# Reordered prologue: the first row group's load, turn and evacuation overlap the edge-index preparation, with new start-up waits and memset order

A Trainium2 kernel in raw Bass, reviewed for correctness before it was run.

## The reference

~~~python
import numpy as np
import jax
import jax.numpy as jnp
def _softmax(x, axis=-1):
    return jax.nn.softmax(x, axis=axis)
def _gelu(x):
    return jax.nn.gelu(x, approximate=True)
def _silu(x):
    return jax.nn.silu(x)
def _sigmoid(x):
    return jax.nn.sigmoid(x)
def _layernorm(x, axis=-1, eps=1e-05):
    m = jnp.mean(x, axis=axis, keepdims=True)
    v = jnp.var(x, axis=axis, keepdims=True)
    return (x - m) / jnp.sqrt(v + eps)
def _scatter_add(tgt, idx, src, axis=0):
    return tgt.at[idx].add(src)
def _segment_sum(src, seg, n):
    return jax.ops.segment_sum(src, seg, n)
kernel_name = 'mk_gnn_resnorm_d1_gnn_r64_535133'
def setup_inputs(seed: int=0):
    np.random.seed(seed)
    _w = jnp.asarray
    def _rec_inputs():
        import jax
        import jax.numpy as jnp
        _gk = jax.random.key(seed)
        x = -0.0002117 + 1 * jax.random.normal(jax.random.fold_in(_gk, 1), (100000, 256), jnp.float32)
        src = jax.random.randint(jax.random.fold_in(_gk, 2), (25000,), 0, 100000, jnp.int32)
        dst = jax.random.randint(jax.random.fold_in(_gk, 3), (25000,), 0, 100000, jnp.int32)
        _o = jnp.argsort(dst, stable=True)
        src = src[_o]
        dst = dst[_o]
        return (x, src, dst)
    x, src, dst = _rec_inputs()
    def _L0_gnn_setup():
        import jax, jax.numpy as jnp
        import numpy as np
        N_NODES = 100000
        N_EDGES = 25000
        D_FEAT = 256
        HIDDEN = 256
        OUT = 256
        def _glorot(key, shape):
            fan_in, fan_out = shape
            lim = np.sqrt(6.0 / (fan_in + fan_out))
            return jax.random.uniform(key, shape, jnp.float32, -lim, lim)
        def _sage_conv(x, src, dst, W_l, b_l, W_r):
            msgs = x[src]
            agg = jax.ops.segment_sum(msgs, dst, num_segments=N_NODES)
            deg = jax.ops.segment_sum(jnp.ones((src.shape[0],), x.dtype), dst, num_segments=N_NODES)
            mean = agg / jnp.maximum(deg, 1.0)[:, None]
            return mean @ W_l + b_l + x @ W_r
        key = jax.random.key(seed)
        ks = jax.random.split(key, 8)
        x = jax.random.normal(ks[0], (N_NODES, D_FEAT), jnp.float32)
        edge_index = jax.random.randint(ks[1], (2, N_EDGES), 0, N_NODES, jnp.int64)
        return {'x': x, 'edge_index': edge_index, 'W1_l': _glorot(ks[2], (D_FEAT, HIDDEN)), 'b1': jnp.zeros((HIDDEN,), jnp.float32), 'W1_r': _glorot(ks[3], (D_FEAT, HIDDEN)), 'W2_l': _glorot(ks[4], (HIDDEN, HIDDEN)), 'b2': jnp.zeros((HIDDEN,), jnp.float32), 'W2_r': _glorot(ks[5], (HIDDEN, HIDDEN)), 'W3': _glorot(ks[6], (HIDDEN, OUT)), 'b3': jnp.zeros((OUT,), jnp.float32)}
    _L0_gnn_all = _L0_gnn_setup()
    _L0_gnn_in = {k: v for k, v in _L0_gnn_all.items() if k in ('W1_l', 'b1', 'W1_r', 'W2_l', 'b2', 'W2_r', 'W3', 'b3')}
    del _L0_gnn_all
    return {'x': x, 'src': src, 'dst': dst, 'L0_gnn_W1_l': _L0_gnn_in['W1_l'], 'L0_gnn_b1': _L0_gnn_in['b1'], 'L0_gnn_W1_r': _L0_gnn_in['W1_r'], 'L0_gnn_W2_l': _L0_gnn_in['W2_l'], 'L0_gnn_b2': _L0_gnn_in['b2'], 'L0_gnn_W2_r': _L0_gnn_in['W2_r'], 'L0_gnn_W3': _L0_gnn_in['W3'], 'L0_gnn_b3': _L0_gnn_in['b3']}
def reference(x, src, dst, L0_gnn_W1_l, L0_gnn_b1, L0_gnn_W1_r, L0_gnn_W2_l, L0_gnn_b2, L0_gnn_W2_r, L0_gnn_W3, L0_gnn_b3):
    import jax
    import jax.numpy as jnp
    def _L0_gnn_ref(x, edge_index, W1_l, b1, W1_r, W2_l, b2, W2_r, W3, b3):
        import jax, jax.numpy as jnp
        import numpy as np
        N_NODES = 100000
        N_EDGES = 25000
        D_FEAT = 256
        HIDDEN = 256
        OUT = 256
        def _glorot(key, shape):
            fan_in, fan_out = shape
            lim = np.sqrt(6.0 / (fan_in + fan_out))
            return jax.random.uniform(key, shape, jnp.float32, -lim, lim)
        def _sage_conv(x, src, dst, W_l, b_l, W_r):
            msgs = x[src]
            agg = jax.ops.segment_sum(msgs, dst, num_segments=N_NODES)
            deg = jax.ops.segment_sum(jnp.ones((src.shape[0],), x.dtype), dst, num_segments=N_NODES)
            mean = agg / jnp.maximum(deg, 1.0)[:, None]
            return mean @ W_l + b_l + x @ W_r
        src, dst = (edge_index[0], edge_index[1])
        h = jax.nn.relu(_sage_conv(x, src, dst, W1_l, b1, W1_r))
        h = jax.nn.relu(_sage_conv(h, src, dst, W2_l, b2, W2_r))
        return h @ W3 + b3
    edge_index = jnp.stack([src, dst])
    x = _layernorm(x + _L0_gnn_ref(x, edge_index, L0_gnn_W1_l, L0_gnn_b1, L0_gnn_W1_r, L0_gnn_W2_l, L0_gnn_b2, L0_gnn_W2_r, L0_gnn_W3, L0_gnn_b3), axis=-1)
    return x
_drawn_inputs = setup_inputs
def setup_inputs(seed=0):
    import zlib
    import numpy as np
    out = dict(_drawn_inputs(seed))
    spreads = {'L0_gnn_b1': (0.0, 0.1), 'L0_gnn_b2': (0.0, 0.1), 'L0_gnn_b3': (0.0, 0.1)}
    factors = {}
    for name, (base, spread) in spreads.items():
        noise = np.random.default_rng([zlib.crc32(name.encode()), seed]).standard_normal(out[name].shape)
        drawn = base * np.exp(spread * noise) if base else spread * noise
        out[name] = jnp.asarray(drawn.astype(out[name].dtype))
    for name, factor in factors.items():
        out[name] = (out[name] * factor).astype(out[name].dtype)
    return out
~~~

## The kernel before

This version passed the check below.

Parts that the change does not touch are left out, as marked.

~~~python
from contextlib import ExitStack
import concourse.bass as bass
from concourse import mybir
P = 128
S = 4
G = S * P
U = 4
EPS = 1e-5
FAR = 1 << 20
def build(nc, x, src, dst, W1_l, b1, W1_r, W2_l, b2, W2_r, W3, b3, out):
    f32, f32r, i32 = mybir.dt.float32, mybir.dt.float32r, mybir.dt.int32
    ALU, ACT = mybir.AluOpType, mybir.ActivationFunctionType
    N, D = x.shape
    E = src.shape[0]
    K = D // P
    NG = -(-N // G)
    NI = NG // U
    NE = -(-E // G)
    EP = NE * G
    NT = EP // P
    Q = EP // 256
    QF, QR = E // 256, E % 256
    assert NG == NI * U and NE == NI and NT == 2 * Q and N < FAR and QF == Q - 1 and D == 256
    HALF = NE
    MIDDLE = HALF // 2
    PEEL = 5
    X1R, X2R, X3, X1L, X2L = range(5)
    with ExitStack() as ctx:
        def sb(name, shape, dt=f32):
            return ctx.enter_context(nc.sbuf_tensor(name, shape, dt))
        def pb(name):
            return ctx.enter_context(nc.psum_tensor(name, [P, K, G], f32))
        def sem(name):
            return ctx.enter_context(nc.semaphore(name))
        h_tab = nc.dram_tensor("h_tab", [2 * EP, D], f32, kind="Internal").ap()
        xdb_tab = nc.dram_tensor("xdb_tab", [EP, D], f32, kind="Internal").ap()
        slot_tab = nc.dram_tensor("slot_tab", [N, 1], i32, kind="Internal").ap()
        seg_tab = nc.dram_tensor("seg_tab", [NE, 2, G], f32, kind="Internal").ap()
# ... lines 39 to 127 left out
        def after(eng, s, value):
            if not (isinstance(value, int) and value <= 0):
                eng.wait_ge(s, value)
        def rows(t, g):
            first = min(g * G, N - G) if isinstance(g, int) else g * G
            return t[bass.ds(first, G), :].rearrange("(p s) d -> p s d", s=S)
        def slots_of(t, j, start=0):
            first = j * G + start
            return t[bass.ds(first, G), :].rearrange("(s p) d -> p s d", p=P)
        def passes(eng, body):
            body(0, True, False)
# ... lines 139 to 144 left out
            with eng.Fori(0, (NE - PEEL - 2) // 4) as m:
                for n in range(4):
                    step(m * 4 + (PEEL + n), (PEEL + n) % 2, 2)
            for j in range(PEEL + (NE - PEEL - 2) // 4 * 4, NE):
                step(j, j % 2, min(NE - 1 - j, 2))
        def slot_use(j, parity, n=16):
            return n * ((j - parity) // 2 + 1) if isinstance(j, int) else (j - parity + 2) * (n // 2)
        def seg_of(b):
            return (seg[:, :, :].rearrange("p a g -> p (a g)"), src_h[:, :, :].rearrange("p s d -> p (s d)"))[b]
        block = ctx.enter_context(nc.Block())
        @block.sync
        def _(sp):
            for n, w in enumerate((W1_r, W2_r, W3, W1_l, W2_l)):
                sp.dma_start(w_raw[:, n], w.rearrange("(k p) n -> p k n", p=P)).then_inc(w_in, 16)
            for n, b in enumerate((b1, b2)):
                for k in range(K):
                    sp.dma_start(bias[:, n, k:k + 1], b[k * P:(k + 1) * P].rearrange("(p a) -> p a", a=1)).then_inc(b_in, 16)
            for row, b in ((b1_row, b1), (b3_row, b3)):
                sp.dma_start(row[:, :], b.rearrange("(a n) -> a n", a=1).to_broadcast([P, D])).then_inc(b_in, 16)
            for u in range(U):
                sp.dma_start(xn[:, u], rows(x, u)).then_inc(x_in[u], 16)
            sp.wait_ge(cleared, 4)
            sp.dma_start(slot_tab.rearrange("(p c) a -> p (c a)", p=125), fill[0:125, :]).then_inc(fill_out, 16)
            sp.wait_ge(prep, PREP_RDEG)
            for h in range(2):
                sp.dma_start(seg_tab[:, 0, h * 256:(h + 1) * 256], same[h:Q:2, :]).then_inc(seg_out, 16)
                sp.dma_start(seg_tab[:, 1, h * 256:(h + 1) * 256], rdeg[h:Q:2, :]).then_inc(seg_out, 16)
            sp.wait_ge(seg_out, 64)
            def store(g, b):
                sp.wait_ge(o_ok, g + 1)
                sp.dma_start(rows(out, g), o[:, b]).then_inc(y_out[b], 16)
            def edge_store(i, u):
                if u == 0:
                    sp.wait_ge(xdb_ok, i + 1)
# ... lines 179 to 182 left out
                if u == 3:
                    sp.wait_ge(dst_ok, (i + 1) * K)
                    sp.dma_start(slots_of(h_tab, i), dst_h[:, :, :]).then_inc(dst_out, 16)
            def body(i, first, last):
                for u in range(U):
                    g = i * U + u
                    if not first:
                        sp.wait_ge(xt_ps, (g - U + 1) * K)
                        sp.wait_ge(xb_ok, g - U + 1)
                        sp.dma_start(xn[:, u], rows(x, g)).then_inc(x_in[u], 16)
                    if not first:
                        store(g - U, u % 2)
                        edge_store(i - 1, u)
# ... lines 196 to 211 left out
            def load(j, b):
                after(sp, c_hd_ps, (j - 1) * K)
                sp.dma_start(xn[:, 2 + b], slots_of(h_tab, j)).then_inc(c_hd_in[b], 16)
                after(sp, c_mean_ok, j - 1)
                sp.dma_start(seg_of(b), seg_tab[bass.ds(j, 1), :, :].rearrange("j a g -> j (a g)").to_broadcast([P, 2 * G]))\
# ... lines 217 to 233 left out
            edge_passes(sp, step)
        @block.gpsimd
        def _(pool):
            staged = pool.alloc_register("staged")
            pool.reg_mov(staged, 1)
            def wait_staged():
                pool.wait_ge(stage_ok, pool.snap(staged, min_val=1, max_val=10 * NE))
                pool.reg_add(staged, staged, 1)
            nc.gpsimd.memset(e_int[:, 0], 0).then_inc(made, 1)
            nc.gpsimd.memset(e_int[:, 1:4], N).then_inc(made, 1)
            pool.wait_ge(made, 2)
            nc.gpsimd.memset(e_int[0:1, 2, 0:1], -1).then_inc(cleared, 1)
            nc.gpsimd.memset(fill, FAR).then_inc(cleared, 1)
            nc.gpsimd.memset(e_idx, 0.0).then_inc(cleared, 1)
            nc.gpsimd.memset(tr, 0.0).then_inc(cleared, 1)
            nc.gpsimd.memset(ones, 1.0).then_inc(cleared, 1)
            nc.gpsimd.memset(run[:, :, :], 0.0).then_inc(cleared, 1)
            nc.gpsimd.memset(eps[:, :], EPS).then_inc(cleared, 1)
            nc.gpsimd.memset(ident[:, :], 0.0).then_inc(made, 1)
            pool.wait_ge(made, 3)
            nc.gpsimd.affine_select(out=ident[:, :], in_=ident[:, :], compare_op=ALU.not_equal, fill=1.0,
                                    base=0, pattern=[[-1, P]], channel_multiplier=1).then_inc(cleared, 1)
            nc.gpsimd.iota(own[:, :], [[P, NT]], base=0, channel_multiplier=1).then_inc(cleared, 1)
            nc.gpsimd.iota(base[:, :], [[P, NT]], base=EP, channel_multiplier=1).then_inc(cleared, 1)
            pool.wait_ge(cleared, 10)
            pool.wait_ge(idx_ok, 6)
            pool.wait_ge(fill_out, 16)
            pool.wait_ge(b_in, 96)
            def gather(i, kind, ps, landed):
                after(pool, landed, 16 * S * i)
                after(pool, ps, i * K)
                if kind == 1:
                    after(pool, xdb_ok, i)
                nc.gpsimd.tensor_copy(e_stage[:, kind], idx[:, kind, bass.ds(i * S, S)]).then_inc(stage_ok, 1)
                wait_staged()
                for s in range(S):
                    nc.gpsimd.indirect_dma_start(
                        out=xe[:, kind, s], out_offset=None, in_=x,
                        in_offset=bass.IndirectOffsetOnAxis(ap=e_stage[:, kind, s:s + 1], axis=0)).then_inc(landed, 16)
            def note_slots(n):
                after(pool, tab_out, 16 * S * n)
                nc.gpsimd.tensor_copy(t_stage[:, 0], idx[:, 2, bass.ds(n * S, S)])
                nc.gpsimd.tensor_copy(t_stage[:, 1], own[:, bass.ds(n * S, S)]).then_inc(stage_ok, 1)
                wait_staged()
                for s in range(S):
                    nc.gpsimd.indirect_dma_start(
                        out=slot_tab, out_offset=bass.IndirectOffsetOnAxis(ap=t_stage[:, 0, s:s + 1], axis=0),
                        in_=t_stage[:, 1, s:s + 1], in_offset=None, bounds_check=N - 1, oob_is_err=False).then_inc(tab_out, 16)
            def keep_slots(m):
                pool.wait_ge(slot_in, 16 * S * (m + 1))
                nc.gpsimd.tensor_copy(slots[:, bass.ds(m * S, S)], t_stage[:, 2]).then_inc(slots_ok, 1)
            def look_up(m):
                if isinstance(m, int) and m == 0:
# ... lines 287 to 289 left out
                after(pool, slots_ok, m)
                nc.gpsimd.tensor_copy(t_stage[:, 0], idx[:, 0, bass.ds(m * S, S)]).then_inc(stage_ok, 1)
                wait_staged()
                for s in range(S):
# ... lines 294 to 301 left out
            def normalise(b):
                for s in range(S):
                    ins = nc.gpsimd.tensor_scalar(o[:, b, s], y[:, b, s], rs[:, b, s:s + 1], nb[:, b, s:s + 1], ALU.mult, ALU.add)
                ins.then_inc(o_ok, 1)
            def body(i, first, last, phase):
                for u in range(U):
                    g = i * U + u
                    b = u % 2
                    after(pool, nb_ok, g - 1)
                    if not first:
                        pool.wait_ge(y_out[b], 8 * (g - 2 - b))
                    pool.wait_ge(x_in[u], 16 * (i + 1))
                    after(pool, y_ok, (g - 1) * K)
                    nc.gpsimd.tensor_tensor(xb[:, b], xn[:, u],
# ... lines 316 to 349 left out
            def fetch(j, b):
                after(pool, c_hs_in[b], 0 if isinstance(j, int) and j < 2 else slot_use(j - 2, b, 16 * S))
                after(pool, c_hs_ps, (j - 1) * K)
                nc.gpsimd.tensor_copy(c_stage[:, b, 0], h_row[:, bass.ds(j * S, S)]).then_inc(stage_ok, 1)
                wait_staged()
                for s in range(S):
# ... lines 356 to 358 left out
            def scatter(j, b):
                after(pool, c_out[b], 0 if isinstance(j, int) and j < 2 else slot_use(j - 2, b, 16 * S))
                nc.gpsimd.tensor_copy(c_stage[:, b, 1], idx[:, 2, bass.ds(j * S, S)]).then_inc(stage_ok, 1)
                wait_staged()
                pool.wait_ge(c_o_ok, pool.snap(scattered, min_val=1, max_val=NE))
# ... lines 364 to 391 left out
        def _(act):
            act.wait_ge(cleared, 1)
            FULL = QF * 256
            act.dma_start(e_int[0:QF, 0], src[0:FULL].rearrange("(q j) -> q j", j=256)).then_inc(e_in, 16)
            act.dma_start(e_int[QF:Q, 0, 0:QR], src[FULL:E].rearrange("(a j) -> a j", a=1)).then_inc(e_in, 16)
            act.dma_start(e_int[0:QF, 1], dst[0:FULL].rearrange("(q j) -> q j", j=256)).then_inc(e_in, 16)
            act.dma_start(e_int[QF:Q, 1, 0:QR], dst[FULL:E].rearrange("(a j) -> a j", a=1)).then_inc(e_in, 16)
            act.dma_start(e_int[0:1, 2, 1:256], dst[0:255].rearrange("(a j) -> a j", a=1)).then_inc(e_in, 16)
            act.dma_start(e_int[1:QF, 2], dst[255:FULL - 1].rearrange("(q j) -> q j", j=256)).then_inc(e_in, 16)
            act.dma_start(e_int[QF:Q, 2, 0:QR + 1], dst[FULL - 1:E].rearrange("(a j) -> a j", a=1)).then_inc(e_in, 16)
            act.dma_start(e_int[0:QF, 3], dst[1:FULL + 1].rearrange("(q j) -> q j", j=256)).then_inc(e_in, 16)
            act.dma_start(e_int[QF:Q, 3, 0:QR - 1], dst[FULL + 1:E].rearrange("(a j) -> a j", a=1)).then_inc(e_in, 16)
            act.wait_ge(w_in, 80)
            nc.scalar.copy(w_hi[:, :, :, :], w_raw[:, :, :, :]).then_inc(w_hi_ok, 1)
            act.wait_ge(b_in, 96)
            act.wait_ge(cleared, 8)
            act.wait_ge(prep, PREP_END)
            def evac_x(g, b):
                for k in range(K):
                    act.wait_ge(xt_ps, g * K + k + 1)
                    nc.scalar.copy(xt_hi[:, b, k], ps_x[:, k]).then_inc(xhi_ok, 1)
            def evac_h(g, n):
                for k in range(K):
                    act.wait_ge(l_ps[n], g * K + k + 1)
                    nc.scalar.activation(h_full[:, n, k], ps_h[n][:, k], ACT.Relu, bias=bias[:, n, k:k + 1]).then_inc(hf_ok[n], 1)
                    act.wait_ge(hf_ok[n], g * K + k + 1)
                    nc.scalar.copy(h_hi[:, n, k], h_full[:, n, k]).then_inc(hhi_ok[n], 1)
            def deviation(g, b):
                act.wait_ge(mv_ok, g + 1)
                nc.scalar.activation(sd[:, b], mv[:, b, :, 1], ACT.Sqrt, bias=eps[:, :]).then_inc(sd_ok, 1)
            def edges(i, u):
                if u == 0:
                    for k in range(K):
                        act.wait_ge(xs_ps, i * K + k + 1)
                        after(act, run_ok, i * K)
                        after(act, xs_ok, i)
                        nc.scalar.copy(xe_full[:, 0, k], ps_x[:, k]).then_inc(xsf_ok, 1)
                if u == 1:
                    for k in range(K):
                        act.wait_ge(xd_ps, i * K + k + 1)
                        after(act, xd_ok, i)
                        nc.scalar.copy(xe_full[:, 1, k], ps_x[:, k]).then_inc(xdf_ok, 1)
                if u == 2:
                    act.wait_ge(mean_ok, i + 1)
                    nc.scalar.copy(mean_hi[:, :, :], mean[:, :, :]).then_inc(mhi_ok, 1)
            def edge_parts(i, u):
                if u == 0:
                    act.wait_ge(xsf_ok, (i + 1) * K)
                    nc.scalar.copy(xe_hi[:, 0], xe_full[:, 0]).then_inc(xshi_ok, 1)
                if u == 1:
                    act.wait_ge(xdf_ok, (i + 1) * K)
                    nc.scalar.copy(xe_hi[:, 1], xe_full[:, 1]).then_inc(xdhi_ok, 1)
            def body(i, first, last):
                for u in range(U):
                    g = i * U + u
                    if first and u == 0:
                        evac_x(g, 0)
                    evac_h(g, 0)
                    edges(i, u)
                    if not (first and u < 2):
                        deviation(g - 2, u % 2)
                    if not (last and u == U - 1):
                        evac_x(g + 1, (u + 1) % 2)
                    evac_h(g, 1)
                    edge_parts(i, u)
                if last:
                    deviation(NG - 2, 0)
                    deviation(NG - 1, 1)
            passes(act, body)
            def front(j, b):
                for k in range(K):
                    act.wait_ge(c_hs_ps, j * K + k + 1)
                    nc.scalar.activation(h_full[:, 0, k], ps_x[:, k], ACT.Relu).then_inc(c_hs_ok, 1)
                for k in range(K):
                    act.wait_ge(c_hd_ps, j * K + k + 1)
                    nc.scalar.activation(xe_hi[:, b, k], ps_h1[:, k], ACT.Relu).then_inc(c_hdhi_ok, 1)
            def mean_high(j, b):
                act.wait_ge(c_mean_ok, j + 1)
                nc.scalar.copy(xt_hi[:, b], mean[:, :, :]).then_inc(c_mhi_ok, 1)
            def second(j, b, k):
                after(act, c_hlo_ok, (j - 1) * K + k + 1)
                act.wait_ge(c_l2_ps, j * K + k + 1)
                nc.scalar.activation(h_full[:, 1, k], ps_h2[:, k], ACT.Relu, bias=bias[:, 1, k:k + 1]).then_inc(c_hf_ok, 1)
                act.wait_ge(c_hf_ok, j * K + k + 1)
                nc.scalar.copy(h_hi[:, b, k], h_full[:, 1, k]).then_inc(c_hhi_ok, 1)
            def deviation_edges(j, b):
                act.wait_ge(c_mv_ok, j + 1)
                nc.scalar.activation(sd[:, b], mv[:, b, :, 1], ACT.Sqrt, bias=eps[:, :]).then_inc(c_sd_ok, 1)
            def finish_edges(j, b):
                after(act, c_out[b], 0 if isinstance(j, int) and j < 2 else slot_use(j - 2, b, 16 * S))
                act.wait_ge(c_nb_ok, j + 1)
                for s in range(S):
                    ins = nc.scalar.activation(o[:, b, s], y[:, b, s], ACT.Identity, bias=nb[:, b, s:s + 1], scale=rs[:, b, s:s + 1])
                ins.then_inc(c_o_ok, 1)
            act.wait_ge(dst_out, 16 * NE)
            act.wait_ge(hlo_ok[1], NG * K)
# ... lines 488 to 504 left out
                if not left:
                    for n, c in ((j - 1, 1 - b), (j, b)):
                        deviation_edges(n, c)
                        finish_edges(n, c)
            edge_passes(act, step)
        @block.vector
        def _(dve):
            done = [0]
            def link(ins):
                done[0] += 1
                ins.then_inc(prep, 1)
                dve.wait_ge(prep, done[0])
            dve.wait_ge(cleared, 7)
            dve.wait_ge(e_in, 16 * 9)
            link(nc.vector.tensor_copy(e_f[0:Q], e_int))
            link(nc.vector.tensor_tensor(same, p_dst, p_prev, ALU.is_equal))
            link(nc.vector.tensor_tensor(seg_last, p_dst, p_next, ALU.not_equal))
            link(nc.vector.tensor_tensor_scan(count, same, ones[0:Q, :], 0.0, ALU.mult, ALU.add))
            link(nc.vector.tensor_tensor_scan(whole, same, ones[0:Q, :], 1.0, ALU.mult, ALU.mult))
            link(nc.vector.tensor_copy(tr[0:Q, 0, 0:1], count[:, 255:256]))
            link(nc.vector.tensor_copy(tr[0:Q, 1, 0:1], whole[:, 255:256]))
            assert done[0] == PREP_ENDS
            dve.wait_ge(turned_pre, 1)
            link(nc.vector.tensor_copy(rows3[0:1, 0:2], ps_y[0:1, 0, 0:256].rearrange("p (n c) -> p n c", n=2)))
            link(nc.vector.tensor_tensor_scan(rows3[0:1, 2, 0:Q], rows3[0:1, 1, 0:Q], rows3[0:1, 0, 0:Q], 0.0, ALU.mult, ALU.add))
            link(nc.vector.tensor_copy(tr[0:1, 2, 1:Q], rows3[0:1, 2, 0:Q - 1]))
            assert done[0] == PREP_CARRY
            dve.wait_ge(turned_pre, 2)
            link(nc.vector.tensor_copy(rows3[:, 1, 0:1], ps_y[:, 0, 0:1]))
            link(nc.vector.scalar_tensor_tensor(count, whole, rows3[0:Q, 1, 0:1], count, ALU.mult, ALU.add))
            link(nc.vector.reciprocal(rdeg[0:Q, :], count))
            assert done[0] == PREP_RDEG
            link(nc.vector.tensor_copy(e_idx[0:Q, 0], p_src))
            link(nc.vector.tensor_scalar(e_idx[0:Q, 1], p_dst, float(N - 1), None, ALU.min))
            link(nc.vector.tensor_scalar(p_prev, p_dst, float(-FAR), None, ALU.add))
            link(nc.vector.tensor_tensor(p_next, p_prev, seg_last, ALU.mult))
            link(nc.vector.tensor_scalar(e_idx[0:Q, 2], p_next, float(FAR), None, ALU.add))
            assert done[0] == PREP_IDX
            dve.wait_ge(w_hi_ok, 1)
            nc.vector.tensor_tensor(w_lo[:, :, :, :], w_raw[:, :, :, :], w_hi[:, :, :, :].bitcast(f32), ALU.subtract).then_inc(w_ok, 1)
            dve.wait_ge(turned_pre, 3)
            for n in range(3):
                for h in range(2):
                    c = (2 * n + h) * P
                    nc.vector.tensor_copy(idx[:, n, h:NT:2], ps_h1[:, c // G, c % G:c % G + Q]).then_inc(idx_ok, 1)
            dve.wait_ge(seg_out, 64)
            dve.wait_ge(fill_out, 16)
            nc.vector.memset(stats[:, :, :], 0.0).then_inc(prep, 1)
            assert done[0] + 1 == PREP_END
            def low_x(g, b):
                for k in range(K):
                    dve.wait_ge(xhi_ok, g * K + k + 1)
                    nc.vector.tensor_tensor(xt_lo[:, b, k], ps_x[:, k], xt_hi[:, b, k].bitcast(f32), ALU.subtract).then_inc(xlo_ok, 1)
            def low_h(g, n):
                for k in range(K):
                    dve.wait_ge(hhi_ok[n], g * K + k + 1)
                    nc.vector.tensor_tensor(h_lo[:, n, k], h_full[:, n, k], h_hi[:, n, k].bitcast(f32), ALU.subtract).then_inc(hlo_ok[n], 1)
            def residual(g, b, l3, y_s):
                for k in range(K):
                    dve.wait_ge(l3, g * K + k + 1)
                    nc.vector.tensor_tensor(y[:, b, 2 * k:2 * k + 2].rearrange("p s d -> p (s d)"), ps_y[:, k],
                                            xb[:, b, 2 * k:2 * k + 2].rearrange("p s d -> p (s d)"), ALU.add).then_inc(y_s, 1)
            def moments(g, b, y_s, stats_s, mv_s):
                sums(g, b, y_s, stats_s)
                averages(g, b, stats_s, mv_s)
            def sums(g, b, y_s, stats_s):
                dve.wait_ge(y_s, (g + 1) * K)
                for s in range(S):
                    ins = nc.vector.bn_stats(stats[:, s], y[:, b, s])
                ins.then_inc(stats_s, 1)
            def averages(g, b, stats_s, mv_s):
                dve.wait_ge(w_hi_ok, 1)
                dve.wait_ge(stats_s, g + 1)
                aggregate(b, mv_s)
            def aggregate(b, mv_s):
                for s in range(S):
                    ins = nc.vector.bn_aggr(mv[:, b, s], stats[:, s])
                ins.then_inc(mv_s, 1)
            def factors(g, b, sd_s, rs_s, nb_s):
                dve.wait_ge(sd_s, g + 1)
# ... lines 585 to 595 left out
            def edges(i, u):
# ... lines 597 to 602 left out
                if u == 3:
                    after(dve, dst_out, 16 * i)
                    for k in range(K):
                        dve.wait_ge(dst_ps, i * K + k + 1)
                        nc.vector.tensor_tensor(dst_h[:, 2 * k:2 * k + 2], ps_x[:, k].rearrange("p (s d) -> p s d", s=2),
                                                b1_row[:, :].unsqueeze(1).to_broadcast([P, 2, D]), ALU.add).then_inc(dst_ok, 1)
            def edge_parts(i, u):
                if u == 0:
                    dve.wait_ge(seg_in, 16 * (i + 1))
                    for k in range(K):
                        dve.wait_ge(xsf_ok, i * K + k + 1)
                        after(dve, run_ok, (i - 1) * K + k + 1)
                        nc.vector.tensor_tensor_scan(run[:, k], seg[:, 0], xe_full[:, 0, k], run[:, k, G - 1:G], ALU.mult, ALU.add)\
                            .then_inc(run_ok, 1)
                if u == 1:
                    dve.wait_ge(xshi_ok, i + 1)
                    nc.vector.tensor_tensor(xe_lo[:, 0], xe_full[:, 0], xe_hi[:, 0].bitcast(f32), ALU.subtract).then_inc(xs_ok, 1)
                    dve.wait_ge(run_ok, (i + 1) * K)
                    nc.vector.tensor_tensor(mean[:, :, :], run[:, :, :], seg[:, 1:2].to_broadcast([P, K, G]), ALU.mult).then_inc(mean_ok, 1)
                if u == 2:
                    dve.wait_ge(xdhi_ok, i + 1)
                    nc.vector.tensor_tensor(xe_lo[:, 1], xe_full[:, 1], xe_hi[:, 1].bitcast(f32), ALU.subtract).then_inc(xd_ok, 1)
                    dve.wait_ge(mhi_ok, i + 1)
                    nc.vector.tensor_tensor(mean_lo[:, :, :], mean[:, :, :], mean_hi[:, :, :].bitcast(f32), ALU.subtract).then_inc(mlo_ok, 1)
            def body(i, first, last):
                for u in range(U):
                    g = i * U + u
                    if first and u == 0:
                        low_x(g, 0)
                    low_h(g, 0)
                    if not (first and u < 2):
                        factors_rows(g - 2, u % 2)
                    edges(i, u)
                    if not (last and u == U - 1):
                        low_x(g + 1, (u + 1) % 2)
                    if not (first and u == 0):
                        residual_rows(g - 1, (u + 1) % 2)
                    edge_parts(i, u)
                    if last and u == 2:
                        dve.wait_ge(slots_ok, NE)
                        nc.vector.tensor_tensor(h_row[:, :], slots[:, :], base[:, :], ALU.min).then_inc(row_ok, 1)
                    low_h(g, 1)
                    if not (first and u == 0):
                        moments_rows(g - 1, (u + 1) % 2)
                if last:
# ... lines 648 to 651 left out
            passes(dve, body)
            nc.vector.memset(run[:, :, G - 1:G], 0.0).then_inc(c_run_ok, K)
            def scan(j, b, k):
                if k == 0:
# ... lines 656 to 669 left out
            def mean_low(j, b):
                dve.wait_ge(c_mhi_ok, j + 1)
                nc.vector.tensor_tensor(xt_lo[:, b], mean[:, :, :], xt_hi[:, b].bitcast(f32), ALU.subtract).then_inc(c_mlo_ok, 1)
            def low_second(j, b, k):
                dve.wait_ge(c_hhi_ok, j * K + k + 1)
                nc.vector.tensor_tensor(h_lo[:, b, k], h_full[:, 1, k], h_hi[:, b, k].bitcast(f32), ALU.subtract).then_inc(c_hlo_ok, 1)
            def residual_edges(j, b):
                dve.wait_ge(c_xb_in[b], slot_use(j, b))
# ... lines 678 to 710 left out
                    dve.wait_ge(o_ok, NG)
                else:
                    residual_edges(j - 1, 1 - b)
                if not left:
                    averages_edges(j - 1, 1 - b)
                    factors_edges(j - 1, 1 - b)
                    residual_edges(j, b)
                    averages_edges(j, b)
                    factors_edges(j, b)
            edge_passes(dve, step)
        @block.tensor
        def _(pe):
            pe.wait_ge(cleared, 8)
            pe.wait_ge(prep, PREP_ENDS)
            for n in range(2):
                ins = nc.tensor.transpose(ps_y[:, 0, n * P:(n + 1) * P], tr[:, n], ident[:, :])
            ins.then_inc(turned_pre, 1)
            pe.wait_ge(prep, PREP_CARRY)
            nc.tensor.transpose(ps_y[:, 0, 0:P], tr[:, 2], ident[:, :]).then_inc(turned_pre, 1)
            pe.wait_ge(prep, PREP_IDX)
            for c in range(6):
                ins = nc.tensor.transpose(ps_h1[:, c // S, c % S * P:(c % S + 1) * P], e_idx[:, c // 2, c % 2 * P:(c % 2 + 1) * P], ident[:, :])
            ins.then_inc(turned_pre, 1)
            pe.wait_ge(w_ok, 1)
            pe.wait_ge(idx_ok, 6)
            def turn(ps, rows_of, k):
                for s in range(S):
                    ins = nc.tensor.transpose(ps[:, k, s * P:(s + 1) * P], rows_of[:, s, k * P:(k + 1) * P], ident[:, :])
                return ins
            def columns(parts, ps, m):
                first = True
                for w, hi, lo in parts:
                    for k in range(K):
                        for wx, a in ((w_hi, hi), (w_lo, hi), (w_hi, lo)):
                            end = k == K - 1 and a is lo and w == parts[-1][0]
                            ins = nc.tensor.matmul(ps[:, m], wx[:, w, k, m * P:(m + 1) * P], a[:, k], start=first, stop=end)
                            first = False
                return ins
            def by_rows(parts, ps, s):
                first = True
                for w, hi, lo in parts:
                    for k in range(K):
                        for a, wx in ((hi, w_hi), (hi, w_lo), (lo, w_hi)):
                            end = k == K - 1 and a is lo and w == parts[-1][0]
                            ins = nc.tensor.matmul(ps[:, s // 2, s % 2 * D:(s % 2 + 1) * D], a[:, k, s * P:(s + 1) * P],
                                                   wx[:, w, k], start=first, stop=end)
                            first = False
                return ins
            def turn_rows(i, u, g):
                pe.wait_ge(x_in[u], 16 * (i + 1))
                for k in range(K):
                    turn(ps_x, xn[:, u], k).then_inc(xt_ps, 1)
            def last_layer(g, b, low_ok, y_s, l3):
                pe.wait_ge(low_ok, (g + 1) * K)
                for s in range(S):
                    if s % 2 == 0:
                        after(pe, y_s, (g - 1) * K + s // 2 + 1)
                    ins = by_rows([(X3, h_hi[:, b], h_lo[:, b])], ps_y, s)
                    if s % 2:
                        ins.then_inc(l3, 1)
            def edges(i, u):
                xs, xd = (xe_hi[:, 0], xe_lo[:, 0]), (xe_hi[:, 1], xe_lo[:, 1])
                if u == 0:
                    pe.wait_ge(xs_in, 16 * S * (i + 1))
                    for k in range(K):
                        turn(ps_x, xe[:, 0], k).then_inc(xs_ps, 1)
                if u == 1:
                    pe.wait_ge(xd_in, 16 * S * (i + 1))
                    for k in range(K):
                        turn(ps_x, xe[:, 1], k).then_inc(xd_ps, 1)
                if u == 2:
                    pe.wait_ge(xs_ok, i + 1)
                    for s in range(S):
                        ins = by_rows([(X1R, *xs)], ps_x, s)
                        if s % 2:
                            ins.then_inc(src_ps, 1)
                if u == 3:
                    pe.wait_ge(mlo_ok, i + 1)
                    pe.wait_ge(xd_ok, i + 1)
                    for s in range(S):
                        ins = by_rows([(X1R, *xd), (X1L, mean_hi, mean_lo)], ps_x, s)
                        if s % 2:
                            ins.then_inc(dst_ps, 1)
            def ps_x_free(i, u):
                if u == 0:
                    pe.wait_ge(xsf_ok, (i + 1) * K)
                if u == 1:
                    pe.wait_ge(xdf_ok, (i + 1) * K)
                if u == 2:
                    pe.wait_ge(src_ok, (i + 1) * K)
                if u == 3:
                    pe.wait_ge(dst_ok, (i + 1) * K)
            def body(i, first, last):
                for u in range(U):
                    g = i * U + u
                    if first and u == 0:
                        turn_rows(i, u, g)
                    pe.wait_ge(xlo_ok, (g + 1) * K)
                    after(pe, hf_ok[0], g * K)
                    for m in range(K):
                        columns([(X1R, xt_hi[:, u % 2], xt_lo[:, u % 2])], ps_h1, m).then_inc(l_ps[0], 1)
                    edges(i, u)
                    if not (first and u == 0):
                        last_layer(g - 1, 1, hlo_ok[1], y_ok, l3_ps)
                    if not (last and u == U - 1):
                        ps_x_free(i, u)
                        turn_rows(i + (u + 1) // U, (u + 1) % U, g + 1)
                    pe.wait_ge(hlo_ok[0], (g + 1) * K)
                    after(pe, hf_ok[1], g * K)
                    for m in range(K):
                        columns([(X2R, h_hi[:, 0], h_lo[:, 0])], ps_h2, m).then_inc(l_ps[1], 1)
                if last:
                    last_layer(NG - 1, 1, hlo_ok[1], y_ok, l3_ps)
            passes(pe, body)
            pe.wait_ge(dst_ok, NE * K)
            pe.wait_ge(hf_ok[1], NG * K)
            def turn_edges(j, b):
                pe.wait_ge(c_hs_in[b], slot_use(j, b, 16 * S))
                after(pe, c_hs_ok, j * K)
                for k in range(K):
                    turn(ps_x, xn[:, b], k).then_inc(c_hs_ps, 1)
                pe.wait_ge(c_hd_in[b], slot_use(j, b))
                after(pe, c_hdlo_ok, j * K)
                for k in range(K):
                    turn(ps_h1, xn[:, 2 + b], k).then_inc(c_hd_ps, 1)
            turn_edges(0, 0)
            def step(j, b, left):
# ... lines 838 to 844 left out
                for m in range(K):
                    columns([(X2R, xe_hi[:, b], xe_lo[:, b]), (X2L, xt_hi[:, b], xt_lo[:, b])], ps_h2, m).then_inc(c_l2_ps, 1)
                if not (isinstance(j, int) and j == 0):
                    last_layer(j - 1, 1 - b, c_hlo_ok, c_y_ok, c_l3_ps)
# ... lines 849 to 851 left out
PREP_ENDS = 7
PREP_CARRY = 10
PREP_RDEG = 13
PREP_IDX = 18
PREP_END = 19
_INS = ["x", "src", "dst", "L0_gnn_W1_l", "L0_gnn_b1", "L0_gnn_W1_r", "L0_gnn_W2_l", "L0_gnn_b2",
        "L0_gnn_W2_r", "L0_gnn_W3", "L0_gnn_b3"]
_OUTS = [((100000, 256), "float32")]
def kernel(**inputs):
# ... lines 861 to 866 left out
    for name in _INS:
        a = _np.ascontiguousarray(inputs[name])
        arrays[f"in_{name}_dram"] = a
        args.append(nc.dram_tensor(f"in_{name}_dram", a.shape, _mybir.dt.from_np(a.dtype), kind="ExternalInput").ap())
    for i, (shape, dtype) in enumerate(_OUTS):
        dt = _mybir.dt.from_np(_np.dtype(dtype))
        args.append(nc.dram_tensor(f"out_{i}_dram", shape, dt, kind="ExternalOutput").ap())
# ... lines 874 to 878 left out
~~~

## The change

The change shortens the start of the kernel. The first group of `x` is loaded before the weights, turned on TensorE as soon as the identity matrix exists, and its high part can be made while VectorE still prepares the edge indices. The memsets on GpSimd are reordered so that what is needed first is cleared first, and the `cleared` thresholds follow. The index transposes move from `ps_h1` to `ps_h2`, so the first layer can start sooner, and the last two weight loads are held back behind the edge loads.

~~~diff
--- before.py
+++ after.py
@@ -153,18 +153,21 @@
             return (seg[:, :, :].rearrange("p a g -> p (a g)"), src_h[:, :, :].rearrange("p s d -> p (s d)"))[b]
         block = ctx.enter_context(nc.Block())
         @block.sync
         def _(sp):
+            sp.dma_start(xn[:, 0], rows(x, 0)).then_inc(x_in[0], 16)
             for n, w in enumerate((W1_r, W2_r, W3, W1_l, W2_l)):
+                if n == 3:
+                    sp.wait_ge(e_in, 16)
                 sp.dma_start(w_raw[:, n], w.rearrange("(k p) n -> p k n", p=P)).then_inc(w_in, 16)
             for n, b in enumerate((b1, b2)):
                 for k in range(K):
                     sp.dma_start(bias[:, n, k:k + 1], b[k * P:(k + 1) * P].rearrange("(p a) -> p a", a=1)).then_inc(b_in, 16)
             for row, b in ((b1_row, b1), (b3_row, b3)):
                 sp.dma_start(row[:, :], b.rearrange("(a n) -> a n", a=1).to_broadcast([P, D])).then_inc(b_in, 16)
-            for u in range(U):
+            for u in range(1, U):
                 sp.dma_start(xn[:, u], rows(x, u)).then_inc(x_in[u], 16)
-            sp.wait_ge(cleared, 4)
+            sp.wait_ge(cleared, 6)
             sp.dma_start(slot_tab.rearrange("(p c) a -> p (c a)", p=125), fill[0:125, :]).then_inc(fill_out, 16)
             sp.wait_ge(prep, PREP_RDEG)
             for h in range(2):
                 sp.dma_start(seg_tab[:, 0, h * 256:(h + 1) * 256], same[h:Q:2, :]).then_inc(seg_out, 16)
@@ -242,18 +245,18 @@
             nc.gpsimd.memset(e_int[:, 0], 0).then_inc(made, 1)
             nc.gpsimd.memset(e_int[:, 1:4], N).then_inc(made, 1)
             pool.wait_ge(made, 2)
             nc.gpsimd.memset(e_int[0:1, 2, 0:1], -1).then_inc(cleared, 1)
-            nc.gpsimd.memset(fill, FAR).then_inc(cleared, 1)
-            nc.gpsimd.memset(e_idx, 0.0).then_inc(cleared, 1)
-            nc.gpsimd.memset(tr, 0.0).then_inc(cleared, 1)
-            nc.gpsimd.memset(ones, 1.0).then_inc(cleared, 1)
-            nc.gpsimd.memset(run[:, :, :], 0.0).then_inc(cleared, 1)
-            nc.gpsimd.memset(eps[:, :], EPS).then_inc(cleared, 1)
             nc.gpsimd.memset(ident[:, :], 0.0).then_inc(made, 1)
             pool.wait_ge(made, 3)
             nc.gpsimd.affine_select(out=ident[:, :], in_=ident[:, :], compare_op=ALU.not_equal, fill=1.0,
                                     base=0, pattern=[[-1, P]], channel_multiplier=1).then_inc(cleared, 1)
+            nc.gpsimd.memset(tr, 0.0).then_inc(cleared, 1)
+            nc.gpsimd.memset(e_idx, 0.0).then_inc(cleared, 1)
+            nc.gpsimd.memset(ones, 1.0).then_inc(cleared, 1)
+            nc.gpsimd.memset(fill, FAR).then_inc(cleared, 1)
+            nc.gpsimd.memset(run[:, :, :], 0.0).then_inc(cleared, 1)
+            nc.gpsimd.memset(eps[:, :], EPS).then_inc(cleared, 1)
             nc.gpsimd.iota(own[:, :], [[P, NT]], base=0, channel_multiplier=1).then_inc(cleared, 1)
             nc.gpsimd.iota(base[:, :], [[P, NT]], base=EP, channel_multiplier=1).then_inc(cleared, 1)
             pool.wait_ge(cleared, 10)
             pool.wait_ge(idx_ok, 6)
@@ -402,11 +405,8 @@
             act.dma_start(e_int[0:QF, 3], dst[1:FULL + 1].rearrange("(q j) -> q j", j=256)).then_inc(e_in, 16)
             act.dma_start(e_int[QF:Q, 3, 0:QR - 1], dst[FULL + 1:E].rearrange("(a j) -> a j", a=1)).then_inc(e_in, 16)
             act.wait_ge(w_in, 80)
             nc.scalar.copy(w_hi[:, :, :, :], w_raw[:, :, :, :]).then_inc(w_hi_ok, 1)
-            act.wait_ge(b_in, 96)
-            act.wait_ge(cleared, 8)
-            act.wait_ge(prep, PREP_END)
             def evac_x(g, b):
                 for k in range(K):
                     act.wait_ge(xt_ps, g * K + k + 1)
                     nc.scalar.copy(xt_hi[:, b, k], ps_x[:, k]).then_inc(xhi_ok, 1)
@@ -440,13 +440,15 @@
                     nc.scalar.copy(xe_hi[:, 0], xe_full[:, 0]).then_inc(xshi_ok, 1)
                 if u == 1:
                     act.wait_ge(xdf_ok, (i + 1) * K)
                     nc.scalar.copy(xe_hi[:, 1], xe_full[:, 1]).then_inc(xdhi_ok, 1)
+            evac_x(0, 0)
+            act.wait_ge(b_in, 96)
+            act.wait_ge(cleared, 8)
+            act.wait_ge(prep, PREP_END)
             def body(i, first, last):
                 for u in range(U):
                     g = i * U + u
-                    if first and u == 0:
-                        evac_x(g, 0)
                     evac_h(g, 0)
                     edges(i, u)
                     if not (first and u < 2):
                         deviation(g - 2, u % 2)
@@ -513,9 +515,9 @@
             def link(ins):
                 done[0] += 1
                 ins.then_inc(prep, 1)
                 dve.wait_ge(prep, done[0])
-            dve.wait_ge(cleared, 7)
+            dve.wait_ge(cleared, 5)
             dve.wait_ge(e_in, 16 * 9)
             link(nc.vector.tensor_copy(e_f[0:Q], e_int))
             link(nc.vector.tensor_tensor(same, p_dst, p_prev, ALU.is_equal))
             link(nc.vector.tensor_tensor(seg_last, p_dst, p_next, ALU.not_equal))
@@ -545,17 +547,19 @@
             dve.wait_ge(turned_pre, 3)
             for n in range(3):
                 for h in range(2):
                     c = (2 * n + h) * P
-                    nc.vector.tensor_copy(idx[:, n, h:NT:2], ps_h1[:, c // G, c % G:c % G + Q]).then_inc(idx_ok, 1)
+                    nc.vector.tensor_copy(idx[:, n, h:NT:2], ps_h2[:, c // G, c % G:c % G + Q]).then_inc(idx_ok, 1)
+            def low_x(g, b):
+                for k in range(K):
+                    dve.wait_ge(xhi_ok, g * K + k + 1)
+                    nc.vector.tensor_tensor(xt_lo[:, b, k], ps_x[:, k], xt_hi[:, b, k].bitcast(f32), ALU.subtract).then_inc(xlo_ok, 1)
+            low_x(0, 0)
+            dve.wait_ge(cleared, 7)
             dve.wait_ge(seg_out, 64)
             dve.wait_ge(fill_out, 16)
             nc.vector.memset(stats[:, :, :], 0.0).then_inc(prep, 1)
             assert done[0] + 1 == PREP_END
-            def low_x(g, b):
-                for k in range(K):
-                    dve.wait_ge(xhi_ok, g * K + k + 1)
-                    nc.vector.tensor_tensor(xt_lo[:, b, k], ps_x[:, k], xt_hi[:, b, k].bitcast(f32), ALU.subtract).then_inc(xlo_ok, 1)
             def low_h(g, n):
                 for k in range(K):
                     dve.wait_ge(hhi_ok[n], g * K + k + 1)
                     nc.vector.tensor_tensor(h_lo[:, n, k], h_full[:, n, k], h_hi[:, n, k].bitcast(f32), ALU.subtract).then_inc(hlo_ok[n], 1)
@@ -626,10 +630,8 @@
                     nc.vector.tensor_tensor(mean_lo[:, :, :], mean[:, :, :], mean_hi[:, :, :].bitcast(f32), ALU.subtract).then_inc(mlo_ok, 1)
             def body(i, first, last):
                 for u in range(U):
                     g = i * U + u
-                    if first and u == 0:
-                        low_x(g, 0)
                     low_h(g, 0)
                     if not (first and u < 2):
                         factors_rows(g - 2, u % 2)
                     edges(i, u)
@@ -719,21 +721,8 @@
                     factors_edges(j, b)
             edge_passes(dve, step)
         @block.tensor
         def _(pe):
-            pe.wait_ge(cleared, 8)
-            pe.wait_ge(prep, PREP_ENDS)
-            for n in range(2):
-                ins = nc.tensor.transpose(ps_y[:, 0, n * P:(n + 1) * P], tr[:, n], ident[:, :])
-            ins.then_inc(turned_pre, 1)
-            pe.wait_ge(prep, PREP_CARRY)
-            nc.tensor.transpose(ps_y[:, 0, 0:P], tr[:, 2], ident[:, :]).then_inc(turned_pre, 1)
-            pe.wait_ge(prep, PREP_IDX)
-            for c in range(6):
-                ins = nc.tensor.transpose(ps_h1[:, c // S, c % S * P:(c % S + 1) * P], e_idx[:, c // 2, c % 2 * P:(c % 2 + 1) * P], ident[:, :])
-            ins.then_inc(turned_pre, 1)
-            pe.wait_ge(w_ok, 1)
-            pe.wait_ge(idx_ok, 6)
             def turn(ps, rows_of, k):
                 for s in range(S):
                     ins = nc.tensor.transpose(ps[:, k, s * P:(s + 1) * P], rows_of[:, s, k * P:(k + 1) * P], ident[:, :])
                 return ins
@@ -759,8 +748,21 @@
             def turn_rows(i, u, g):
                 pe.wait_ge(x_in[u], 16 * (i + 1))
                 for k in range(K):
                     turn(ps_x, xn[:, u], k).then_inc(xt_ps, 1)
+            pe.wait_ge(cleared, 3)
+            turn_rows(0, 0, 0)
+            pe.wait_ge(prep, PREP_ENDS)
+            for n in range(2):
+                ins = nc.tensor.transpose(ps_y[:, 0, n * P:(n + 1) * P], tr[:, n], ident[:, :])
+            ins.then_inc(turned_pre, 1)
+            pe.wait_ge(prep, PREP_CARRY)
+            nc.tensor.transpose(ps_y[:, 0, 0:P], tr[:, 2], ident[:, :]).then_inc(turned_pre, 1)
+            pe.wait_ge(prep, PREP_IDX)
+            for c in range(6):
+                ins = nc.tensor.transpose(ps_h2[:, c // S, c % S * P:(c % S + 1) * P], e_idx[:, c // 2, c % 2 * P:(c % 2 + 1) * P], ident[:, :])
+            ins.then_inc(turned_pre, 1)
+            pe.wait_ge(w_ok, 1)
             def last_layer(g, b, low_ok, y_s, l3):
                 pe.wait_ge(low_ok, (g + 1) * K)
                 for s in range(S):
                     if s % 2 == 0:
@@ -802,10 +804,8 @@
                     pe.wait_ge(dst_ok, (i + 1) * K)
             def body(i, first, last):
                 for u in range(U):
                     g = i * U + u
-                    if first and u == 0:
-                        turn_rows(i, u, g)
                     pe.wait_ge(xlo_ok, (g + 1) * K)
                     after(pe, hf_ok[0], g * K)
                     for m in range(K):
                         columns([(X1R, xt_hi[:, u % 2], xt_lo[:, u % 2])], ps_h1, m).then_inc(l_ps[0], 1)
@@ -814,8 +814,10 @@
                         last_layer(g - 1, 1, hlo_ok[1], y_ok, l3_ps)
                     if not (last and u == U - 1):
                         ps_x_free(i, u)
                         turn_rows(i + (u + 1) // U, (u + 1) % U, g + 1)
+                    if first and u == 0:
+                        pe.wait_ge(idx_ok, 6)
                     pe.wait_ge(hlo_ok[0], (g + 1) * K)
                     after(pe, hf_ok[1], g * K)
                     for m in range(K):
                         columns([(X2R, h_hi[:, 0], h_lo[:, 0])], ps_h2, m).then_inc(l_ps[1], 1)
~~~

## The check

The check is the build for the chip, then a run in the instruction-level simulator with its race detector on. The run must end, and the outputs must be finite and agree with the reference within bounds. The ways it can end:

A. it passes
B. a data race: two accesses to the same memory (SBUF, PSUM or DRAM) that nothing orders, a PSUM bank conflict among them
C. a semaphore race: a wait that different increments can meet, or an increment or clear that is not ordered with a wait and can change what the wait sees
D. deadlock or hang: instructions wait on each other for ever, whether the build finds the cycle, the simulator stops, or the run times out
E. NaN or inf turns up in an output or on the way
F. wrong values: finite, but they differ from the reference by more than the check allows
G. a read of memory that was never written or still holds another tile's data, or an access out of bounds
H. the build refuses the kernel: no space, an operand or instruction that the hardware rules do not allow, or a check of the builder such as low-precision accumulation
I. the chip stops the program with an error

## The review, before the run

**`cleared` counts.** Every increment comes from GpSimd in program order. The new order is `e_int` -1 (1), `ident` (2), `tr` (3), `e_idx` (4), `ones` (5), `fill` (6), `run` (7), `eps` (8), `own` (9), `base` (10).
- SP waits 6 before it sends `fill`. PE waits 3, which covers `ident` and `tr`.
- DVE waits 5 before the scans that read `ones`, then 7 before the loop that reads `run`. ACT waits 8 before `eps`.
- PE reads rows `Q:128` of `e_idx`, which only GpSimd wrote. The chain is `cleared` 5 on DVE, then `prep` 18 on PE.

All thresholds match.

**`ps_x`.** PE writes it in `turn_rows(0, 0, 0)` after `x_in[0]` reaches 16. ACT reads it after `xt_ps`, and DVE reads it after `xhi_ok`. PE overwrites it in `edges(0, 0)` only after `xlo_ok` reaches 2. The calls removed from `body` are each made once before it, so the counts of `xt_ps`, `xhi_ok` and `xlo_ok` do not change.

**`ps_h2`.** Six 128-column transposes fill columns 0 to 767 of two banks, and DVE copies them into `idx`. The next writer is the second layer, behind `pe.wait_ge(idx_ok, 6)`. The first layer writes `ps_h1`, which is now idle. No bank conflict appears.

**Deadlock.** ACT issues all nine edge loads before `act.wait_ge(w_in, 80)`, so SP's wait on `e_in` cannot close a cycle. Behind `act.wait_ge(w_in, 80)`, `evac_x(0, 0)` adds only a wait for PE's early turn. `low_x(0, 0)` adds only a wait for ACT. SP's `fill` and `seg_tab` stores need GpSimd and `prep` 13; `prep` 13 stands behind PE's early turn, which needs only GpSimd and SP's first load.

**Aliasing.** `fill`, `e_int`, `e_idx`, `tr` and `ones` are passed as ready-made views, and their declarations are not shown. `xt_hi[:, 0]` and `xt_lo[:, 0]` are now written before `seg_out`, `fill_out` and `PREP_END`. If either shares bytes with a preparation view whose use is not ordered before the write, that is a data race. Nothing visible says so. `xn` was already loaded without waiting for the preparation.

**`e_in`, the least trusted place.** SP now executes `sp.wait_ge(e_in, 16)` between weights 2 and 3. ACT issues nine DMAs back to back, each `.then_inc(e_in, 16)`, with no wait between them, for a total of 144. The only earlier wait, `dve.wait_ge(e_in, 16 * 9)`, needs every increment and is unambiguous.

The new wait stops at 16 while up to nine transfers are in flight, so the increments that meet it are not determined. The Trainium skill page "DMA: Bandwidth & Descriptors" says completion is not FIFO per issuing engine. It also says that a transfer issued from SP or ACT that uses k engines has its other 16 − k increments posted at once.

With `QF = 97`, a prime outer dimension, the page's rule gives k = 1 for the first load. It posts 15 early, and any increment of the second load can supply the sixteenth. The wait can therefore pass before any particular load has landed.

No data depends on this wait, since it only paces the weight traffic, so values would stay right. A detector that asks which increments satisfy each wait would still object.

The rest of the kernel avoids this pattern. It has `x_in[u]` per slot, and `y_out[b]`, `c_hd_in[b]` and `c_out[b]` per parity. The batched `landed` waits cover whole batches, and the next batch is issued only after the wait.

**Numerics, shapes and initialisation.** The arithmetic, tiles and dtypes do not change. The bias is still waited for before `evac_h`, and every buffer read early is written first.

Chances: A 28%, B 9%, C 56%, D 2%, E 1%, F 1%, G 2%, H 1%, I 0%.

Forecast: C.

## The result

The version failed with a semaphore race.

~~~text
SemaphoreRace: SP (I-57) waits for semaphore $104 e_in >= 16, which can be met by Activation (I-1817) (incremented it to 16) and also by Activation (I-1825) (incremented it to 144): on hardware the wait may pass after either.
~~~

## The repair

A later version passed the same check. Against the failing version:

~~~diff
--- before.py
+++ after.py
@@ -151,19 +151,19 @@
             return n * ((j - parity) // 2 + 1) if isinstance(j, int) else (j - parity + 2) * (n // 2)
         def seg_of(b):
             return (seg[:, :, :].rearrange("p a g -> p (a g)"), src_h[:, :, :].rearrange("p s d -> p (s d)"))[b]
         block = ctx.enter_context(nc.Block())
         @block.sync
         def _(sp):
             sp.dma_start(xn[:, 0], rows(x, 0)).then_inc(x_in[0], 16)
             for n, w in enumerate((W1_r, W2_r, W3, W1_l, W2_l)):
                 if n == 3:
-                    sp.wait_ge(e_in, 16)
+                    sp.wait_ge(cleared, 5)
                 sp.dma_start(w_raw[:, n], w.rearrange("(k p) n -> p k n", p=P)).then_inc(w_in, 16)
             for n, b in enumerate((b1, b2)):
                 for k in range(K):
                     sp.dma_start(bias[:, n, k:k + 1], b[k * P:(k + 1) * P].rearrange("(p a) -> p a", a=1)).then_inc(b_in, 16)
             for row, b in ((b1_row, b1), (b3_row, b3)):
                 sp.dma_start(row[:, :], b.rearrange("(a n) -> a n", a=1).to_broadcast([P, D])).then_inc(b_in, 16)
             for u in range(1, U):
                 sp.dma_start(xn[:, u], rows(x, u)).then_inc(x_in[u], 16)
             sp.wait_ge(cleared, 6)
~~~

## Why

**The fault.** The change put a wait on a partial count inside SP's weight loop:

`if n == 3:` / `sp.wait_ge(e_in, 16)`

The semaphore `e_in` is raised only by ACT's edge loads. ACT issues nine of them in straight-line code, from `act.dma_start(e_int[0:QF, 0], ...)` to `act.dma_start(e_int[QF:Q, 3, 0:QR - 1], ...)`. Each ends in `.then_inc(e_in, 16)`, and no wait stands between them. The total is 9 × 16 = 144.

The threshold 16 is one load's worth out of nine that may all be in flight. Nothing orders their completions against each other, so which increments lift `e_in` to 16 is not determined.

**The message.** The tool names two increments that can meet the wait: I-1817, which brought the count to 16 in this run, and I-1825, which brought it to 144. From 1817 to 1825 is nine numbers, and 144 is the full total. This fits the first and the ninth edge load, which are not trips of a loop. In another order of completion the ninth load could be the one that satisfies SP, so the wait does not identify its producer.

The same semaphore was safe before the change. Its only other wait in the printed code is `dve.wait_ge(e_in, 16 * 9)`, which needs all nine increments, so the order of arrival cannot matter. Other waits on several loads sharing a semaphore in the prologue, such as `act.wait_ge(w_in, 80)` and `act.wait_ge(b_in, 96)`, also ask for the whole sum, 5 × 16 and 6 × 16.

**The repair.** One line changes: `sp.wait_ge(e_in, 16)` becomes `sp.wait_ge(cleared, 5)`. `cleared` is incremented by 1 from GpSimd instructions in one program order, and the fifth is the memset of `ones`. One known increment therefore meets the threshold. SP and DVE already used `cleared` this way, with `sp.wait_ge(cleared, 6)` and `dve.wait_ge(cleared, 5)`.

The new wait cannot close a cycle. Up to the fifth increment GpSimd waits only for its own `made`, at 2 and 3. ACT's `act.wait_ge(w_in, 80)` then depends on SP, and SP depends on GpSimd.

This cures the race, because the ambiguous wait is gone. It also changes what the wait means. SP now holds the last two weights, and what it issues after them, until part of the clearing is done, not until the edge loads have raised `e_in` to 16. No buffer needed the old order: in the printed code `w_raw` is written by SP and read only after `w_in` reaches 80 or a later signal, and the version before loaded all five weights with no wait.

**What has nothing to do with it.** The repaired version keeps all the rest of the change and passes. The memset order, the other `cleared` thresholds, the move of the index transposes to `ps_h2`, the early `turn_rows`, `evac_x` and `low_x`, and the later `pe.wait_ge(idx_ok, 6)` are therefore cleared by that run.

**Not settled.** No timing is shown, so whether either wait makes the start faster is unknown. The message lists two candidates; that the seven loads between them are candidates too follows from the code, not from the tool text.

## On a chip

The values would very probably stay right, because no data depends on this wait: passing early only lets the loads of `W1_l` and `W2_l`, and what SP issues after them, start sooner, and `w_raw` is still guarded by `act.wait_ge(w_in, 80)`. The ambiguity itself is real on the chip, since the Trainium skill page "DMA: Bandwidth & Descriptors" says that DMAs in flight which share a semaphore can fill each other's count. The harmlessness rests on reading the code and was not run on a chip.

## The review in hindsight

The review was right and named the exact line. The deciding step was to set the threshold 16 against the nine increments in flight and to contrast it with `dve.wait_ge(e_in, 16 * 9)`, which "needs every increment and is unambiguous".

It then kept two questions apart: whether any data depends on the wait, and whether the wait has one possible producer. It found that the first answer is no and still forecast the race, because the second answer is also no.

Its other closings held. The `cleared` recount, the reuse of `ps_h2` and, apart from the replaced wait on `e_in`, the absence of a deadlock are borne out by the repaired version, which keeps the rest of those lines and passes. The suspicion about aliased preparation views, left open for lack of declarations, drew no report in that run. No real flaw shows in the reasoning behind the forecast.

## What to carry to other kernels

When a change adds a wait on a DMA semaphore that already exists, count every increment that may be in flight at that point. A threshold below the full sum of an unordered batch can be met by any of its members, even if the full-sum wait elsewhere is sound. The check objected here although the wait only paced traffic, so a pacing wait should use a semaphore whose increments come in one order, as `cleared` does here, or one that is waited for at the full sum of its transfers in flight.
